# A change to a kernel

A Trainium2 kernel in raw Bass. Each change is traced through the code before it is run; then its result is given, and at the end why.

## The inputs

The reference program's inputs, by name, type and shape:

~~~text
x: float32 [8, 128, 128]
ctx_1024: float32 [8, 120, 128]
mask_BxSxS2_bf0: bool [8, 128, 120]
L0_attn_ln_g: float32 [128]
L0_attn_ln_b: float32 [128]
L0_attn_w_qkvb: float32 [128, 512]
L0_attn_b_qkvb: float32 [512]
L0_attn_w_out: float32 [128, 128]
L0_attn_b_out: float32 [128]
L0_xattn_Wq: float32 [128, 1024]
L0_xattn_Wk: float32 [128, 1024]
L0_xattn_Wv: float32 [128, 1024]
L0_xattn_Wr: float32 [128, 1024]
L0_xattn_ub_w: float32 [64]
L0_xattn_vb_w: float32 [64]
L0_xattn_head_w: float32 [128, 16]
L0_xattn_Wo: float32 [1024, 128]
L0_xattn_ln_g: float32 [128]
L0_xattn_ln_b: float32 [128]
L0_ffn_Wg: float32 [128, 8]
L0_ffn_W1: float32 [8, 128, 176]
L0_ffn_W2: float32 [8, 128, 176]
L0_ffn_W3: float32 [8, 176, 128]
L0_ffn_Ws1: float32 [128, 352]
L0_ffn_Ws2: float32 [128, 352]
L0_ffn_Ws3: float32 [352, 128]
~~~

## The kernel

This version passes the check below. Parts that the changes do not touch are left out, as marked.

~~~python
import concourse.bass as bass
from concourse import mybir
from contextlib import ExitStack
B, T, C = 8, 128, 128
NH, DH = 16, 8
CH = 16
NC = T // CH
J = 120
XH, DK = 16, 64
PAIRS = XH // 2
GB = 4
NG = B // GB
GT = GB * T
EXP, HID = 8, 176
REST = HID - 128
SHID = 352
HCH = EXP + EXP // 2 + 3
BANK = 512
LN_EPS = 1e-5
NORM_EPS = 1e-6
SCALE = float(C) ** -0.5
NEG = -2.0 ** 60
def layer(nc, x, ctxT, mask, w_qkvb, w_out, cols, rows, consts, Wq, Wk, WvT, WrT, Wo, head_w, rot_tab,
# ... lines 24 to 27 left out
    ALU = mybir.AluOpType
    ACT = mybir.ActivationFunctionType
    AX = mybir.AxisListType.X
    ctx = ExitStack()
    with ctx:
        def sb(name, shape, dt=fp32):
            return ctx.enter_context(nc.sbuf_tensor(name, shape, dt))
        def sem(name):
            return ctx.enter_context(nc.semaphore(name))
# ... lines 37 to 68 left out
        REGION = 19200
        region = sb("region", [128, REGION])
        at = [0]
        def cut(*shape, p=128):
            n = 1
            for s in shape:
                n *= s
            assert at[0] + n <= REGION, at[0] + n
            a = region[0:p, at[0]:at[0] + n]
            at[0] += n
            names = "abcd"[:len(shape)]
            if len(shape) == 1:
                return a
            return a.rearrange(f"p ({' '.join(names)}) -> p {' '.join(names)}",
                               **dict(zip(names, shape)))
        nT = cut(B * T)
# ... lines 85 to 100 left out
        VO = region[:, 0:XH * C].rearrange("p (q n) -> p q n", q=4)
        inv_x = vT
        attT = sq
        kk = xn.rearrange("p b t -> p (b t)")
        gT = kk
        at[0] = 0
        hqu = cut(4, GT)
# ... lines 108 to 117 left out
        def hid(i):
            return hid_head[:, i, :] if i < HCH - 3 else hqu[:, i - (HCH - 3), :]
        fT = sb("fT", [128, B * T])
        terms = sb("terms", [128, 2, B, 2 * DH + 2])
        upd = sb("upd", [128, 2, B])
        ps = ctx.enter_context(nc.psum_tensor("ps", [128, 8, BANK], fp32))
        ld = {n: sem("ld_" + n) for n in
              ["x0", "x1", "cols", "rows", "ident", "same", "sel", "wqkvb", "wout", "ctx", "Wk", "Wv", "Wq",
               "Wr", "Wo", "tail", "mask", "moe"]}
        var_ready = sem("var_ready")
        rs_ready = sem("rs_ready")
        xn_ready = sem("xn_ready")
        z_ready = sem("z_ready")
        zT_ps = sem("zT_ps")
        nT_ready = sem("nT_ready")
        k_ps = sem("k_ps")
        kT_ready = sem("kT_ready")
        sq_ready = sem("sq_ready")
        norm_ps = sem("norm_ps")
        norm_ready = sem("norm_ready")
        inv_spread = sem("inv_spread")
        inv_ps = sem("inv_ps")
        inv_used = sem("inv_used")
        small_ready = sem("small_ready")
        beta_ps = sem("beta_ps")
        beta_ready = sem("beta_ready")
        v_ps = sem("v_ps")
        v_ready = sem("v_ready")
        q_ps = sem("q_ps")
        q_ready = sem("q_ready")
        kk_ready = sem("kk_ready")
        kk_ps = sem("kk_ps")
        share_ready = sem("share_ready")
        values_ready = sem("values_ready")
        spread_ps = sem("spread_ps")
# ... lines 153 to 201 left out
        CTX_UNITS = [("k", g, p) for g in range(NG) for p in range(PAIRS)] + \
                    [("vo", 0, q) for q in range(4)] + \
                    [("v", b, q) for b in range(B) for q in range(4)]
        CTX_PARTS = (6, 12, 18, 24, 30, 35, 38, 39, 44, 47, len(CTX_UNITS))
        SCAN_OPS = 5
        CTX_LATE = T - 15
        TAIL = 8
        NU = NG * XH
        NP = NU // 2
        TURNED, SCORES, SCALED, TURN, VALUES = 1, 2, 3, 4, 5
        STEPS = NU + VALUES
        GATES_AT = (1, XH // 2)
        HALF = XH - 1 + VALUES
        POST_AT = {HALF + 1: (0, 1), HALF + 2: (2,), HALF + 3: (3, 4), HALF + 4: (5, 6), HALF + 5: (7, 8),
                   HALF + 6: (9,), HALF + 7: (10,)}
        Z3_AT = HALF + 8
        ROUTE_AT = Z3_AT + 1
        UP_FROM = NU + SCORES - 1
        UP_EARLY = STEPS - UP_FROM
        DOWN = (1, 2, 0)
        ROUTE_BESIDE = ((), (0, 1), (2, 3, 4, 5, 6, 7, 8), (9, 10, 11, 12))
        S_BANK, W_BANKS, HQ_BANK, PT_BANK, Y_BANK, MISC = 0, (2, 5), 3, 4, 6, 7
        def w_bank(k):
            return W_BANKS[k % 2]
        def quad(n):
            return 2 * (n // 8) + n % 2, (n % 8) // 2
        def up_bank(u):
            return 0 if u % 2 else 2
        def expert(m, e):
            return 2 * e + m - 1
        block = ctx.enter_context(nc.Block())
        @block.sync
        def _(sp):
            for h in range(2):
                sp.dma_start(xs[:, h * GB:(h + 1) * GB, :],
                             x[h * GB:(h + 1) * GB, :, :].rearrange("b t c -> t b c")).then_inc(ld[f"x{h}"], 16)
            sp.dma_start(ctxT_s, ctxT).then_inc(ld["ctx"], 16)
            sp.dma_start(Wk_s, Wk).then_inc(ld["Wk"], 16)
# ... lines 240 to 265 left out
        def _(pool):
            nc.gpsimd.memset(neg_half[:, :], -0.5).then_inc(pool_own, 1)
            pool.wait_ge(pool_own, 1)
            def inverse_roots(i, g):
                pool.wait_ge(var_ready, i + 1)
                nc.gpsimd.tensor_tensor(rs[:, g * GB:(g + 1) * GB], var[:, g * GB:(g + 1) * GB],
                                        neg_half[:, 0:GB], ALU.pow).then_inc(rs_ready, 1)
# ... lines 273 to 279 left out
            kv = kT.rearrange("p (b t) -> p b t", b=B)
            kkv = kk.rearrange("p (b t) -> p b t", b=B)
            nc.gpsimd.memset(kkv[:, :, T - 1:T], 0.0).then_inc(kk_ready, 1)
            nc.gpsimd.tensor_tensor(kkv[:, :, 0:T - 1], kv[:, :, 0:T - 1], kv[:, :, 1:T],
                                    ALU.mult).then_inc(kk_ready, 1)
            pool.wait_ge(ld["rows"], 16)
            nc.gpsimd.tensor_tensor(xs[:, :, :], xs[:, :, :],
# ... lines 287 to 289 left out
            for i in range(4, 6):
                inverse_roots(i, i % 2)
            for k in range(NU):
                pool.wait_ge(w_sines, k + 1)
                pool.wait_ge(w_cosines, k + 1)
# ... lines 295 to 302 left out
        def _(act):
            act.dma_start(cols_s[:, :], cols).then_inc(ld["cols"], 16)
            def ctx_out(i):
                kind, a, h = CTX_UNITS[i]
                act.wait_ge(ctxp_ps, i + 1)
                if kind == "k":
                    nc.scalar.activation(hk[:, a, h, :, :],
                                         ps[:, 4 + i % 3, 0:GB * J].rearrange("p (b j) -> p b j", b=GB),
                                         ACT.Copy).then_inc(ctxp_ev, 1)
                elif kind == "vo":
                    nc.scalar.activation(VO[:, h, :], ps[:, 4 + i % 3, :], ACT.Copy).then_inc(ctxp_ev, 1)
                else:
                    nc.scalar.activation(hvo[:, a, h, :], ps[0:J, 4 + i % 3, :], ACT.Copy).then_inc(ctxp_ev, 1)
            def ctx_part_out(part):
                for i in range(CTX_PARTS[part - 1], CTX_PARTS[part]):
                    ctx_out(i)
            for i in range(CTX_PARTS[0]):
                ctx_out(i)
            act.wait_ge(ld["cols"], 16)
            for h in range(2):
                act.wait_ge(zT_ps, h + 1)
                nc.scalar.activation(nT[:, h * GT:(h + 1) * GT], ps[:, h, :], ACT.Identity,
                                     scale=cols_s[:, 0:1], bias=cols_s[:, 1:2]).then_inc(nT_ready, 1)
            for h in range(2):
                act.wait_ge(k_ps, h + 1)
                nc.scalar.activation(sq[:, h * GT:(h + 1) * GT], ps[:, 2 + h, :], ACT.Square,
                                     bias=cols_s[:, 3:4]).then_inc(sq_ready, 1)
                nc.scalar.activation(kT[:, h * GT:(h + 1) * GT], ps[:, 2 + h, :], ACT.Identity,
                                     bias=cols_s[:, 3:4]).then_inc(kT_ready, 1)
            act.wait_ge(norm_ps, 1)
            nc.scalar.activation(inv[:, :], ps[:, 4, 0:B * NH], ACT.Sqrt).then_inc(norm_ready, 1)
            def spread_out(dst, c, u):
                act.wait_ge(spread_ps, 4 * c + u + 1)
                j = 4 * (u % 2)
                return nc.scalar.activation(
                    dst[:, c % 2, :, :, j:j + 4].rearrange("p t b j -> p j b t"),
                    ps[:, u, :].rearrange("p (j b t) -> p j b t", j=4, b=B), ACT.Copy).then_inc(spread_ev, 1)
            def last_column(dst, src, c):
                return nc.scalar.activation(dst[:, c % 2, :, :, DH].rearrange("p t b -> p b t"),
                                            src.rearrange("p (b t) -> p b t", b=B)[:, :, c * CH:(c + 1) * CH],
                                            ACT.Copy)
            def chunk_out(c):
                if c >= 2:
                    act.wait_ge(scan_done, c - 1)
                spread_out(kx, c, 0)
                spread_out(kx, c, 1)
                last_column(kx, gT, c)
                last_column(mx, vT, c).then_inc(kx_ready, 1)
                if c >= 2:
                    act.wait_ge(att_ps, c - 1)
                spread_out(qx, c, 2)
                spread_out(qx, c, 3)
            def att_out(c):
                act.wait_ge(att_ps, c + 1)
                nc.scalar.activation(attT.rearrange("p (b t) -> p b t", b=B)[:, :, c * CH:(c + 1) * CH],
                                     ps[:, 7, (c % 2) * B * CH:(c % 2 + 1) * B * CH]
                                     .rearrange("p (b t) -> p b t", b=B), ACT.Copy).then_inc(att_ev, 1)
            act.wait_ge(small_ready, 1)
            for h in range(2):
                act.wait_ge(beta_ps, h + 1)
                nc.scalar.activation(beta[:, h * GT:(h + 1) * GT], ps[:, 6 + h, :], ACT.Tanh,
                                     bias=small[:, 0:1], scale=0.5).then_inc(beta_ready, 1)
            spread_out(kx, 0, 0)
            spread_out(kx, 0, 1)
            for h in range(2):
                act.wait_ge(v_ps, h + 1)
                nc.scalar.activation(vT[:, h * GT:(h + 1) * GT], ps[:, 2 + h, :], ACT.Identity,
                                     bias=cols_s[:, 4:5]).then_inc(v_ready, 1)
            act.wait_ge(share_ready, 2)
            last_column(kx, gT, 0)
            act.wait_ge(values_ready, 1)
            last_column(mx, vT, 0).then_inc(kx_ready, 1)
            for h in range(2):
                act.wait_ge(q_ps, h + 1)
                nc.scalar.activation(qT[:, h * GT:(h + 1) * GT], ps[:, 6 + h, :], ACT.Identity,
                                     bias=cols_s[:, 2:3]).then_inc(q_ready, 1)
            spread_out(qx, 0, 2)
            spread_out(qx, 0, 3)
            act.wait_ge(relb_ps, 1)
            for r in range(2):
                nc.scalar.activation(relb[:, r:XH:2], ps[:, 6 + r, r:XH:2], ACT.Copy).then_inc(relb_ready, 1)
# ... lines 384 to 394 left out
            def queries_out(g):
                act.wait_ge(qnT_ps, g + 1)
                nc.scalar.activation(qT[:, g * GT:(g + 1) * GT], ps[:, MISC if g else W_BANKS[0], :],
                                     ACT.Copy).then_inc(qT_ready, 1)
            def hq_out(pair):
                act.wait_ge(hq_ps, pair + 1)
                if pair >= 4:
                    act.wait_ge(s_ps, 2 * (pair - 4) + 2)
                nc.scalar.activation(hqu[:, pair % 4, :], ps[:, HQ_BANK, :], ACT.Identity,
                                     scale=SCALE, bias=small[:, 1:2]).then_inc(hq_ev, 1)
            def swap(k):
                n = k % XH
                act.wait_ge(w_ps, k + 1)
                if k >= 2:
                    act.wait_ge(w_ready, k - 1)
                for r in (0, 64):
                    ins = nc.scalar.activation(wsw[r:r + 64, k % 2, :], ps[64 - r:128 - r, w_bank(k), :],
                                               ACT.Identity, bias=relb[64 - r:128 - r, n:n + 1])
                ins.then_inc(w_swapped, 1)
            def gates_out(g):
                b0, b1 = g * GB, (g + 1) * GB
                act.wait_ge(gate_ps, g + 1)
                nc.scalar.activation(gate[:, b0:b1, :], ps[:, MISC, b0 * XH:b1 * XH]
                                     .rearrange("p (b n) -> p b n", b=GB), ACT.Tanh, scale=0.5).then_inc(gate_t, 1)
            def exponentials(k):
                act.wait_ge(max_ready, k + 1)
                if k >= 4:
                    act.wait_ge(pT_ps, k - 3)
                for b in range(GB):
                    c = GB * k + b
                    ins = nc.scalar.activation(pbuf[:, k % 4, b, :], ps[:, S_BANK + k % 2, b * J:(b + 1) * J],
                                               ACT.Exp, bias=nmax[:, c:c + 1], accum_out=rsum[:, c:c + 1])
                ins.then_inc(p_ready, 1)
            def z3_out(g):
                act.wait_ge(z3T_ps, g + 1)
                nc.scalar.activation(qT[:, g * GT:(g + 1) * GT], ps[:, MISC, :], ACT.Copy).then_inc(z3T_ready, 1)
            def gate_act(g, i):
                u = g * HCH + i
                act.wait_ge(up_ps, u + 1)
                if u >= 3:
                    act.wait_ge(hid_ready, u - 2)
                nc.scalar.activation(gact[:, u % 3, :], ps[:, up_bank(u), :], ACT.Silu).then_inc(act_ready, 1)
            def route_exponentials(g):
                act.wait_ge(route_sub, g + 1)
                nc.scalar.activation(rt[:, 2, :, :], rt[:, 1, :, :], ACT.Exp).then_inc(route_exp, 1)
            nc.scalar.activation(ident_b[:, :], ident[:, :], ACT.Copy).then_inc(identb_ready, 1)
# ... lines 441 to 443 left out
            for s in range(STEPS):
                if s < NU:
                    swap(s)
                if SCORES <= s < NU + SCORES:
                    exponentials(s - SCORES)
                if s in GATES_AT:
                    gates_out(GATES_AT.index(s))
                if s % 2 == 0 and s // 2 + 1 < NP:
                    hq_out(s // 2 + 1)
                if s == Z3_AT:
# ... lines 454 to 465 left out
        def _(dve):
            count = [0]
            norms = [0]
            def own(ins):
                ins.then_inc(vec, 1)
                count[0] += 1
            def settle():
                dve.wait_ge(vec, count[0])
            def stats(src, b0, b1):
                for b in range(b0, b1):
                    own(nc.vector.bn_stats(st[:, b, :], src[:, b, :]))
            def aggregate(b0, b1):
                settle()
                for b in range(b0, b1):
                    own(nc.vector.bn_aggr(mv[:, b, :], st[:, b, :]))
            def variance(b0, b1):
                settle()
                nc.vector.tensor_scalar(var[:, b0:b1], mv[:, b0:b1, 1], LN_EPS, None, ALU.add).then_inc(var_ready, 1)
                norms[0] += 1
            def normalise(dst, src, b0, b1, n, ready=None):
                dve.wait_ge(rs_ready, n)
                for b in range(b0, b1):
                    ins = nc.vector.tensor_scalar(dst[:, b, :], src[:, b, :], mv[:, b, 0:1], rs[:, b:b + 1],
                                                  ALU.subtract, ALU.mult)
                    if ready is None:
                        own(ins)
                    else:
                        ins.then_inc(ready, 1)
            own(nc.vector.memset(hist[:, :, :, :], 0.0))
            own(nc.vector.memset(terms[:, :, :, :], 0.0))
            settle()
            own(nc.vector.memset(hist[:, :, :, DH], 1.0))
            for h in range(2):
                dve.wait_ge(ld[f"x{h}"], 16)
                stats(xs, h * GB, (h + 1) * GB)
                aggregate(h * GB, (h + 1) * GB)
                variance(h * GB, (h + 1) * GB)
            dve.wait_ge(ld["cols"], 16)
            nc.vector.tensor_scalar(small[:, 0:1], cols_s[:, 5:6], 0.5, None, ALU.mult)
            own(nc.vector.tensor_scalar(small[:, 1:2], cols_s[:, 6:7], SCALE, None, ALU.mult))
            own(nc.vector.tensor_tensor(small[:, 2:3], cols_s[:, 7:8], cols_s[:, 6:7], ALU.subtract))
            for h in range(2):
                normalise(xn, xs, h * GB, (h + 1) * GB, h + 1, xn_ready)
                dve.wait_ge(xn_ready, (h + 1) * GB)
                stats(xn, h * GB, (h + 1) * GB)
                aggregate(h * GB, (h + 1) * GB)
                variance(h * GB, (h + 1) * GB)
            nc.vector.tensor_scalar(small[:, 3:4], small[:, 2:3], SCALE, None, ALU.mult).then_inc(small_ready, 1)
            for h in range(2):
                normalise(z, xn, h * GB, (h + 1) * GB, h + 3, z_ready)
            dve.wait_ge(norm_ready, 1)
            own(nc.vector.tensor_scalar(inv[:, :], inv[:, :], NORM_EPS, None, ALU.max))
            settle()
            own(nc.vector.reciprocal(inv[:, :], inv[:, :]))
            settle()
            for h in range(2):
                nc.vector.tensor_copy(inv_x[:, h * GT:(h + 1) * GT].rearrange("p (n j) -> p n j", j=DH),
                                      inv[:, h * GB * NH:(h + 1) * GB * NH].unsqueeze(2)
                                      .to_broadcast([128, GB * NH, DH])).then_inc(inv_spread, 1)
            dve.wait_ge(beta_ready, 2)
            dve.wait_ge(inv_ps, 1)
            r = ps[:, 6:8, :].rearrange("p a n -> p (a n)")
            own(nc.vector.scalar_tensor_tensor(beta, beta, 1.0, r, ALU.add, ALU.mult))
            settle()
            nc.vector.scalar_tensor_tensor(fT[:, :], beta, -0.5, r, ALU.mult, ALU.mult).then_inc(inv_used, 1)
            dve.wait_ge(inv_used, 1)
            fv = fT[:, :].rearrange("p (b t) -> p b t", b=B)
            gv = gT.rearrange("p (b t) -> p b t", b=B)
            dve.wait_ge(kk_ps, 2)
            for h in range(2):
                nc.vector.tensor_tensor(gv[:, h * GB:(h + 1) * GB, 0:T - 1],
                                        ps[:, 4 + h, :].rearrange("p (b t) -> p b t", b=GB)[:, :, 0:T - 1],
                                        fv[:, h * GB:(h + 1) * GB, 1:T], ALU.mult).then_inc(share_ready, 1)
            own(nc.vector.memset(gv[:, :, T - 1:T], 0.0))
            dve.wait_ge(v_ready, 2)
            settle()
            nc.vector.scalar_tensor_tensor(vT, beta, 0.5, vT, ALU.mult, ALU.mult).then_inc(values_ready, 1)
            def reads(t):
                c, s = t // CH, t % CH
                dve.wait_ge(kx_ready, c + 1)
                ft = fT[:, :].rearrange("p (b t) -> p t b", b=B)[:, t, :]
                return nc.vector.tensor_tensor(mx[:, c % 2, s, :, 0:DH], kx[:, c % 2, s, :, 0:DH],
                                               ft.unsqueeze(2).to_broadcast([128, B, DH]), ALU.mult)
            def read_state(t, prev):
                return nc.vector.tensor_tensor(terms[:, (t - 1) % 2, :, DH + 1:], hist[:, prev % CH, :, :],
                                               mx[:, (t // CH) % 2, t % CH, :, :], ALU.mult)
            def update(t):
                return nc.vector.tensor_reduce(upd[:, t % 2, :], terms[:, (t - 1) % 2, :, DH:], AX, ALU.add)
            def attend(c, s0, s1):
                nc.vector.tensor_tensor(qx[:, c % 2, s0:s1, :, :], hist[:, s0:s1, :, 0:DH], qx[:, c % 2, s0:s1, :, :],
                                        ALU.mult).then_inc(scan_done, 1)
            own(reads(0))
            own(reads(1))
            settle()
            own(read_state(0, -1))
            settle()
            update(0).then_inc(scan_step, 1)
            for t in range(T):
                c, s = t // CH, t % CH
                done = SCAN_OPS * t + 1 - (1 if t == T - 1 else 0)
                if t + 2 < T:
                    reads(t + 2).then_inc(scan_step, 1)
                dve.wait_ge(scan_step, done)
                n = done + (1 if t + 2 < T else 0)
                nc.vector.tensor_tensor(terms[:, t % 2, :, 0:DH + 1], kx[:, c % 2, s, :, :],
                                        upd[:, t % 2, :].unsqueeze(2).to_broadcast([128, B, DH + 1]),
                                        ALU.mult).then_inc(scan_step, 1)
                if t < T - 1:
                    read_state(t + 1, t - 1).then_inc(scan_step, 1)
                dve.wait_ge(scan_step, n + 1)
                nc.vector.tensor_tensor(hist[:, t % CH, :, 0:DH], hist[:, (t - 1) % CH, :, 0:DH],
                                        terms[:, t % 2, :, 0:DH], ALU.add).then_inc(scan_step, 1)
                if t < T - 1:
                    dve.wait_ge(scan_step, n + 2)
# ... lines 580 to 606 left out
            def maximum(k):
                dve.wait_ge(s_ps, k + 1)
                nc.vector.tensor_reduce(nmax[:, GB * k:GB * k + GB],
                                        ps[:, S_BANK + k % 2, 0:GB * J].rearrange("p (b j) -> p b j", b=GB),
                                        AX, ALU.max, negate=True).then_inc(max_ready, 1)
            def denominators(k):
                dve.wait_ge(p_ready, k + 1)
                own(nc.vector.reciprocal(rden[:, k % 2, :], rsum[:, GB * k:GB * k + GB]))
            def gate_over_denominator(k):
                g, n = k // XH, k % XH
                settle()
                own(nc.vector.tensor_tensor(rden[:, k % 2, :], rden[:, k % 2, :],
                                            gate[:, g * GB:(g + 1) * GB, n], ALU.mult))
            def scale_rows(k):
                settle()
                nc.vector.tensor_tensor(pbuf[:, k % 4, :, :], pbuf[:, k % 4, :, :],
                                        rden[:, k % 2, :].unsqueeze(2).to_broadcast([128, GB, J]),
                                        ALU.mult).then_inc(p_scaled, 1)
            def table(i):
                return turn_s[:, i * T:(i + 1) * T].unsqueeze(1).to_broadcast([128, GB, T])
            def sines(k):
                n = k % XH
                dve.wait_ge(w_swapped, k + 1)
                if k >= 4:
                    dve.wait_ge(s_ps, k - 3)
                nc.vector.scalar_tensor_tensor(wrot[:, k % 4, :].rearrange("p (b i) -> p b i", b=GB),
                                               ps[:, w_bank(k), :].rearrange("p (b i) -> p b i", b=GB),
                                               relb[:, n:n + 1], table(0), ALU.add, ALU.mult).then_inc(w_sines, 1)
            def cosines(k):
                v = wsw[:, k % 2, :].rearrange("p (b i) -> p b i", b=GB)
                nc.vector.tensor_tensor(v, v, table(1), ALU.mult).then_inc(w_cosines, 1)
            def turned_out(k):
                dve.wait_ge(pT_ps, k + 1)
                if k >= 4:
                    dve.wait_ge(y_ps, k - 3)
                nc.vector.tensor_copy(pT[:, k % 4, :, :], ps[0:J, PT_BANK, :].rearrange("p (b i) -> p b i", b=GB)
                                      ).then_inc(pT_ready, 1)
            def post(g, stage):
# ... lines 645 to 670 left out
                elif stage == 9:
                    variance(b0, b1)
                else:
                    normalise(qn, xs, b0, b1, 8 + 2 * g, z3_ready)
            POST = 11
            def logits(g):
                dve.wait_ge(route_ps, g + 1)
                nc.vector.tensor_copy(rt[:, 0, :, :], ps[:, MISC, 0:GB * EXP].rearrange("p (b e) -> p b e", b=GB)
                                      ).then_inc(logits_ready, 1)
            def route(g, stage):
# ... lines 681 to 695 left out
                elif stage in (3, 4, 5):
                    d = 1 << (stage - 3)
                    a, b_ = (6, 7) if stage != 4 else (7, 6)
                    own(nc.vector.tensor_copy(rt[:, b_, :, 0:d], rt[:, a, :, 0:d]))
                    own(nc.vector.tensor_tensor(rt[:, b_, :, d:EXP], rt[:, a, :, d:EXP],
# ... lines 701 to 719 left out
            ROUTE = 13
            def hidden(g, i):
                u = g * HCH + i
                dve.wait_ge(act_ready, u + 1)
                if i == 0 and g:
                    dve.wait_ge(down_ps, g * GB * 3)
                nc.vector.tensor_tensor(hid(i), gact[:, u % 3, :], ps[:, up_bank(u) + 1, :],
                                        ALU.mult).then_inc(hid_ready, 1)
            def experts_sum(b):
                for part, m in enumerate(DOWN):
# ... lines 730 to 738 left out
                    for e in range(4):
# ... lines 740 to 745 left out
                        if e == 3:
                            ins.then_inc(down_used, 1)
                        else:
                            own(ins)
            def attended(g):
                b0, b1 = g * GB, (g + 1) * GB
                dve.wait_ge(y_ps, (g + 1) * XH)
                nc.vector.tensor_tensor(qn[:, b0:b1, :], qn[:, b0:b1, :],
                                        ps[:, Y_BANK, :].rearrange("p (b c) -> p b c", b=GB),
                                        ALU.add).then_inc(y_ready, 1)
            dve.wait_ge(ld["tail"], 48)
            dve.wait_ge(relb_ready, 2)
            for s in range(STEPS):
                k = s - SCALED
                scaling = 0 <= k < NU
                if scaling and k % XH == 0:
                    g = k // XH
                    dve.wait_ge(gate_t, g + 1)
                    own(nc.vector.tensor_scalar(gate[:, g * GB:(g + 1) * GB, :], gate[:, g * GB:(g + 1) * GB, :],
                                                0.5, 0.5, ALU.mult, ALU.add))
                if TURNED <= s < NU + TURNED:
                    sines(s - TURNED)
                if scaling:
                    denominators(k)
                if scaling:
                    gate_over_denominator(k)
                if TURNED <= s < NU + TURNED:
                    cosines(s - TURNED)
                if scaling:
                    scale_rows(k)
                if SCORES <= s < NU + SCORES:
                    maximum(s - SCORES)
                if TURN <= s < NU + TURN:
                    turned_out(s - TURN)
                if s == HALF:
                    attended(0)
                for stage in POST_AT.get(s, ()):
                    post(0, stage)
                if s == ROUTE_AT:
                    logits(0)
                for stage in (2 * (s - ROUTE_AT - 1), 2 * (s - ROUTE_AT - 1) + 1):
                    if 0 <= stage < ROUTE:
                        route(0, stage)
# ... lines 789 to 806 left out
            for b in range(GB, B):
                experts_sum(b)
        @block.tensor
        def _(pe):
            def ctx_project(i):
# ... lines 812 to 815 left out
                if kind == "k":
                    nc.tensor.matmul(ps[:, bank, 0:GB * J], Wk_s[:, h * 128:(h + 1) * 128],
                                     ctxT_s[:, a * GB:(a + 1) * GB, :], start=True, stop=True).then_inc(ctxp_ps, 1)
                elif kind == "vo":
                    for n in range(XH):
# ... lines 821 to 823 left out
                        r = 64 * (n % 2)
                        ins = nc.tensor.matmul(ps[:, bank, place * C:(place + 1) * C], WvT_s[r:r + 64, n // 2, :],
                                               Wo_s[r:r + 64, n // 2, :], start=True, stop=True)
                    ins.then_inc(ctxp_ps, 1)
                else:
                    nc.tensor.matmul(ps[0:J, bank, :], ctxT_s[:, a, :], VO[:, h, :],
                                     start=True, stop=True).then_inc(ctxp_ps, 1)
            def ctx_part(part):
                for i in range(CTX_PARTS[part - 1] if part else 0, CTX_PARTS[part]):
                    ctx_project(i)
            pe.wait_ge(ld["ctx"], 16)
# ... lines 835 to 838 left out
            for b in range(B):
                pe.wait_ge(z_ready, b + 1)
                ins = nc.tensor.transpose(ps[:, b // GB, (b % GB) * T:(b % GB + 1) * T], z[:, b, :], ident[:, :])
                if b % GB == GB - 1:
                    ins.then_inc(zT_ps, 1)
            pe.wait_ge(ld["wqkvb"], 16)
            def project(m, bank, done):
                for h in range(2):
                    pe.wait_ge(nT_ready, h + 1)
                    nc.tensor.matmul(ps[:, bank + h, :], wqkvb_s[:, m * C:(m + 1) * C], nT[:, h * GT:(h + 1) * GT],
                                     start=True, stop=True).then_inc(done, 1)
            def spread(c, u):
                src = kT if u < 2 else qT[:, :]
                n = B * CH
                for j in range(4):
                    ins = nc.tensor.matmul(
                        ps[:, u, j * n:(j + 1) * n], sel[:, 4 * (u % 2) + j, :],
                        src.rearrange("p (b t) -> p b t", b=B)[:, :, c * CH:(c + 1) * CH],
                        start=True, stop=True)
                ins.then_inc(spread_ps, 1)
            def spread_chunk(c):
                for u in range(4):
                    pe.wait_ge(spread_ev, 4 * c + u - 3)
                    spread(c, u)
            def head_sums(src, ready, bank, done):
                for h in range(2):
                    pe.wait_ge(ready, h + 1)
                    nc.tensor.matmul(ps[:, bank + h, :], same_head[:, :], src[:, h * GT:(h + 1) * GT],
                                     start=True, stop=True).then_inc(done, 1)
            project(1, 2, k_ps)
            project(3, 6, beta_ps)
            pe.wait_ge(ld["same"], 16)
            pe.wait_ge(sq_ready, 2)
            for b in range(B):
                ins = nc.tensor.matmul(ps[:, 4, b * NH:(b + 1) * NH], sq[:, b * T:(b + 1) * T],
                                       same_head[:, :].rearrange("p (h j) -> p h j", j=DH)[:, :, 0],
                                       start=True, stop=True)
            ins.then_inc(norm_ps, 1)
            pe.wait_ge(ld["sel"], 16)
            pe.wait_ge(kT_ready, 2)
            spread(0, 0)
            spread(0, 1)
            pe.wait_ge(beta_ready, 2)
            for b in range(B):
                pe.wait_ge(inv_spread, b // GB + 1)
                ins = nc.tensor.matmul(ps[:, 6 + b // GB, (b % GB) * T:(b % GB + 1) * T],
                                       inv_x[:, b * C:(b + 1) * C],
                                       ident[:, :], start=True, stop=True)
            ins.then_inc(inv_ps, 1)
            pe.wait_ge(norm_ready, 1)
            pe.wait_ge(kk_ready, 2)
            head_sums(kk, kk_ready, 4, kk_ps)
            project(2, 2, v_ps)
            pe.wait_ge(inv_used, 1)
            project(0, 6, q_ps)
            pe.wait_ge(v_ready, 2)
            pe.wait_ge(q_ready, 2)
            spread(0, 2)
            spread(0, 3)
            def attend(c):
                cuts = (0, CH) if c < NC - 1 else (0, CH - TAIL, CH)
                if c >= 1:
                    pe.wait_ge(att_ev, c)
                o = ps[:, 7, (c % 2) * B * CH:(c % 2 + 1) * B * CH].rearrange("p (b t) -> p b t", b=B)
                for part in range(len(cuts) - 1):
                    if part:
                        ctx_part(NC + 1)
                    pe.wait_ge(scan_done, c + 1 + part)
                    t0, t1 = cuts[part], cuts[part + 1]
                    for j in range(DH):
                        ins = nc.tensor.matmul(o[:, :, t0:t1], wout_s,
                                               qx[:, c % 2, t0:t1, :, j].rearrange("p t b -> p b t"),
                                               start=(j == 0), stop=(j == DH - 1))
                ins.then_inc(att_ps, 1)
            pe.wait_ge(ld["Wr"], 16)
            pe.wait_ge(small_ready, 1)
            for n in range(XH):
                r = 64 * (n % 2)
                ins = nc.tensor.matmul(ps[:, 6 + n % 2, n:n + 1], WrT_s[r:r + 64, n // 2, :], small[r:r + 64, 3:4],
                                       start=True, stop=True)
            ins.then_inc(relb_ps, 1)
            spread_chunk(1)
            pe.wait_ge(ld["Wv"], 16)
            pe.wait_ge(ld["wout"], 16)
            pe.wait_ge(relb_ready, 2)
            pe.wait_ge(share_ready, 2)
            pe.wait_ge(ld["Wo"], 16)
            ctx_part(1)
            for c in range(NC - 2):
                attend(c)
                spread_chunk(c + 2)
                ctx_part(c + 2)
            attend(NC - 2)
            pe.wait_ge(scan_step, SCAN_OPS * CTX_LATE)
            ctx_part(NC)
            attend(NC - 1)
            pe.wait_ge(att_ev, NC)
            pe.wait_ge(spread_ev, 4 * NC)
            for b in range(B):
                ins = nc.tensor.transpose(ps[:, b // GB, (b % GB) * C:(b % GB + 1) * C],
                                          attT[:, b * T:(b + 1) * T], ident[:, :])
                if b % GB == GB - 1:
# ... lines 941 to 943 left out
            def queries(g):
                for bl in range(GB):
                    pe.wait_ge(qn_ready, g * GB + bl + 1)
                    ins = nc.tensor.transpose(ps[:, MISC if g else W_BANKS[0], bl * T:(bl + 1) * T],
                                              qn[:, g * GB + bl, :], ident[:, :])
                ins.then_inc(qnT_ps, 1)
            def hq_project(pair):
                g, p = pair // PAIRS, pair % PAIRS
                if pair:
                    pe.wait_ge(hq_ev, pair)
                nc.tensor.matmul(ps[:, HQ_BANK, :], Wq_s[:, p * 128:(p + 1) * 128],
                                 qT[:, g * GT:(g + 1) * GT], start=True, stop=True).then_inc(hq_ps, 1)
            def relative(k):
                n, r = k % XH, 64 * (k % 2)
                pe.wait_ge(hq_ev, k // 2 + 1)
                if k >= 2:
                    pe.wait_ge(w_swapped, k - 1)
                    pe.wait_ge(w_sines, k - 1)
                nc.tensor.matmul(ps[:, w_bank(k), :], WrT_s[r:r + 64, n // 2, :], hqu[r:r + 64, (k // 2) % 4, :],
                                 start=True, stop=True).then_inc(w_ps, 1)
            def scores(k):
# ... lines 965 to 967 left out
                if k >= 2:
                    pe.wait_ge(p_ready, k - 1)
                nc.tensor.matmul(ps[:, bank, 0:GB * J], ident_b[:, :], maskadd[:, g * GB:(g + 1) * GB, :],
                                 start=True, stop=False)
                for bl in range(GB):
                    tok = slice(bl * T, (bl + 1) * T)
                    nc.tensor.matmul(ps[:, bank, bl * J:(bl + 1) * J], wrot[:, k % 4, tok], turn_s[:, 2 * T:],
                                     start=False, stop=False)
                    ins = nc.tensor.matmul(ps[:, bank, bl * J:(bl + 1) * J], hqu[r:r + 64, (k // 2) % 4, tok],
                                           hk[r:r + 64, g, n // 2, bl, :],
                                           start=False, stop=(bl == GB - 1))
                ins.then_inc(s_ps, 1)
            def turn(k):
                pe.wait_ge(p_scaled, k + 1)
                if k:
                    pe.wait_ge(pT_ready, k)
                for bl in range(GB):
                    ins = nc.tensor.transpose(ps[0:J, PT_BANK, bl * T:(bl + 1) * T], pbuf[:, k % 4, bl, :],
                                              ident[:, :])
                ins.then_inc(pT_ps, 1)
            def values(k):
                g, n = k // XH, k % XH
                q, place = quad(n)
                pe.wait_ge(pT_ready, k + 1)
                if g and n == 0:
                    pe.wait_ge(y_ready, g)
                for bl in range(GB):
                    ins = nc.tensor.matmul(ps[:, Y_BANK, bl * C:(bl + 1) * C], pT[:, k % 4, bl, :],
                                           hvo[:, g * GB + bl, q, place * C:(place + 1) * C],
                                           start=(n == 0 and bl == 0), stop=(n == XH - 1 and bl == GB - 1))
                ins.then_inc(y_ps, 1)
            def gates(g):
                if g:
                    pe.wait_ge(gate_t, g)
                for b in range(g * GB, (g + 1) * GB):
                    ins = nc.tensor.matmul(ps[:, MISC, b * XH:(b + 1) * XH], qT[:, b * T:(b + 1) * T], hw_s[:, :],
                                           start=True, stop=True)
                ins.then_inc(gate_ps, 1)
            def turn_z3(g):
                for bl in range(GB):
                    pe.wait_ge(z3_ready, g * GB + bl + 1)
                    ins = nc.tensor.transpose(ps[:, MISC, bl * T:(bl + 1) * T], qn[:, g * GB + bl, :], ident[:, :])
                ins.then_inc(z3T_ps, 1)
            def route(g):
                pe.wait_ge(z3T_ready, g + 1)
                for bl in range(GB):
                    b = g * GB + bl
                    ins = nc.tensor.matmul(ps[:, MISC, bl * EXP:(bl + 1) * EXP], qT[:, b * T:(b + 1) * T], Wg_s[:, :],
                                           start=True, stop=True)
                ins.then_inc(route_ps, 1)
            def up(g, i):
                u = g * HCH + i
                if u >= 2:
                    pe.wait_ge(hid_ready, u - 1)
                if u == 1:
                    pe.wait_ge(p_ready, NU)
                bank = up_bank(u)
                nc.tensor.matmul(ps[:, bank, :], W1_s[:, i, :], qT[:, g * GT:(g + 1) * GT],
                                 start=True, stop=True)
                nc.tensor.matmul(ps[:, bank + 1, :], W2_s[:, i, :], qT[:, g * GT:(g + 1) * GT],
                                 start=True, stop=True).then_inc(up_ps, 1)
            def down(g):
                pe.wait_ge(hid_ready, (g + 1) * HCH - 3)
                for bl in range(GB):
                    if g == 0 and bl == 1:
                        pe.wait_ge(logits_ready, 1)
                        turn_z3(1)
                    if g == 0 and bl == 2:
                        route(1)
                    b = g * GB + bl
                    tok = slice(bl * T, (bl + 1) * T)
                    for part, m in enumerate(DOWN):
# ... lines 1040 to 1043 left out
                        if m == 0:
                            pe.wait_ge(hid_ready, (g + 1) * HCH)
                            for s in range(3):
                                r = 128 if s < 2 else SHID - 256
                                ins = nc.tensor.matmul(ps[:, bank, 0:C], hid(12 + s)[0:r, tok],
                                                       W3_s[0:r, 12 + s, :], start=(s == 0), stop=(s == 2))
# ... lines 1050 to 1068 left out
            for s in range(STEPS):
# ... lines 1070 to 1088 left out
                if s == UP_FROM:
                    pe.wait_ge(ld["moe"], 48)
                    pe.wait_ge(w_swapped, NU)
                    pe.wait_ge(w_sines, NU)
                if s >= UP_FROM:
                    up(0, s - UP_FROM)
# ... lines 1095 to 1103 left out
    def heads(w):
        return np.ascontiguousarray(w.reshape(C, DK, XH).transpose(0, 2, 1).reshape(C, XH * DK))
    def by_pair(w):
        return np.ascontiguousarray(w.reshape(DK, PAIRS, 2, C).transpose(2, 0, 1, 3).reshape(128, PAIRS, C))
# ... lines 1108 to 1118 left out
    def up(w, ws):
        o = np.zeros((C, HCH, 128), np.float32)
        o[:, :EXP] = w[:, :, :128].transpose(1, 0, 2)
        for e in range(EXP):
            r = 64 * (e % 2)
            o[:, EXP + e // 2, r:r + REST] = w[e, :, 128:]
        o[:, 12] = ws[:, 0:128]
        o[:, 13] = ws[:, 128:256]
        o[:, 14, :SHID - 256] = ws[:, 256:]
        return o
# ... lines 1129 to 1153 left out
def kernel(**inputs):
# ... lines 1155 to 1161 left out
    for name, a in laid.items():
        a = np.ascontiguousarray(a)
        arrays[f"in_{name}"] = a
        args.append(nc.dram_tensor(f"in_{name}", a.shape, mb.dt.from_np(a.dtype), kind="ExternalInput").ap())
    args.append(nc.dram_tensor("out", (B, T, C), mb.dt.float32, kind="ExternalOutput").ap())
# ... lines 1167 to 1170 left out
~~~

## The check

Each version is built for the chip and then run in the instruction-level simulator with its race detector on. The run must end, and the outputs must be finite and agree with the reference within bounds. A version can fail by a data race, a semaphore race, a deadlock, NaN or inf, wrong values, a read of memory that it has not written, or a refusal by the build. The simulator fills memory that was never written with NaN and refuses most reads of bytes that still belong to an earlier tile. The race detector takes semaphore waits and drains, with what follows from them, as order. Queue order serves between TensorE's matmuls and transposes, except in the row-tile case below; on another engine it does not order a compute instruction's write after an earlier compute instruction's read, whatever the distance. It also counts as data races, when nothing orders them, two engines on one PSUM bank and 32-partition quadrant, reads included; two matmuls from different row tiles of one tiling mode into one bank and quadrant; and two Pool instructions in which different Q7 cores both read or both write the same 16 partitions, the cores being counted from each operand's start partition. A wait on an engine's compute instruction covers its earlier compute instructions. Most reads of SBUF or PSUM bytes last written under another tensor's name are refused, padding included.

## Change 1, to the kernel above

~~~diff
--- before.py
+++ after.py
@@ -133,6 +133,8 @@
         k_ps = sem("k_ps")
         kT_ready = sem("kT_ready")
         sq_ready = sem("sq_ready")
+        zero_ready = sem("zero_ready")
+        table_ready = sem("table_ready")
         norm_ps = sem("norm_ps")
         norm_ready = sem("norm_ready")
         inv_spread = sem("inv_spread")
@@ -221,6 +223,10 @@
         DOWN = (1, 2, 0)
         ROUTE_BESIDE = ((), (0, 1), (2, 3, 4, 5, 6, 7, 8), (9, 10, 11, 12))
         S_BANK, W_BANKS, HQ_BANK, PT_BANK, Y_BANK, MISC = 0, (2, 5), 3, 4, 6, 7
+        def turned(s):
+            if s == SCORES:
+                return (s - TURNED, s)
+            return (s - TURNED,) if TURNED <= s < NU + TURNED and s != SCORES + TURNED else ()
         def w_bank(k):
             return W_BANKS[k % 2]
         def quad(n):
@@ -316,6 +322,8 @@
             def ctx_part_out(part):
                 for i in range(CTX_PARTS[part - 1], CTX_PARTS[part]):
                     ctx_out(i)
+            act.wait_ge(zero_ready, 1)
+            nc.scalar.activation(upd[:, 0, 0:1], terms[:, 0, 0, 0:1], ACT.Sqrt).then_inc(table_ready, 1)
             for i in range(CTX_PARTS[0]):
                 ctx_out(i)
             act.wait_ge(ld["cols"], 16)
@@ -327,6 +335,7 @@
                 act.wait_ge(k_ps, h + 1)
                 nc.scalar.activation(sq[:, h * GT:(h + 1) * GT], ps[:, 2 + h, :], ACT.Square,
                                      bias=cols_s[:, 3:4]).then_inc(sq_ready, 1)
+            for h in range(2):
                 nc.scalar.activation(kT[:, h * GT:(h + 1) * GT], ps[:, 2 + h, :], ACT.Identity,
                                      bias=cols_s[:, 3:4]).then_inc(kT_ready, 1)
             act.wait_ge(norm_ps, 1)
@@ -492,8 +501,9 @@
                     else:
                         ins.then_inc(ready, 1)
             own(nc.vector.memset(hist[:, :, :, :], 0.0))
-            own(nc.vector.memset(terms[:, :, :, :], 0.0))
+            nc.vector.memset(terms[:, :, :, :], 0.0).then_inc(zero_ready, 1)
             settle()
+            dve.wait_ge(zero_ready, 1)
             own(nc.vector.memset(hist[:, :, :, DH], 1.0))
             for h in range(2):
                 dve.wait_ge(ld[f"x{h}"], 16)
@@ -524,7 +534,7 @@
                                       .to_broadcast([128, GB * NH, DH])).then_inc(inv_spread, 1)
             dve.wait_ge(beta_ready, 2)
             dve.wait_ge(inv_ps, 1)
-            r = ps[:, 6:8, :].rearrange("p a n -> p (a n)")
+            r = ps[:, 4:6, :].rearrange("p a n -> p (a n)")
             own(nc.vector.scalar_tensor_tensor(beta, beta, 1.0, r, ALU.add, ALU.mult))
             settle()
             nc.vector.scalar_tensor_tensor(fT[:, :], beta, -0.5, r, ALU.mult, ALU.mult).then_inc(inv_used, 1)
@@ -534,7 +544,7 @@
             dve.wait_ge(kk_ps, 2)
             for h in range(2):
                 nc.vector.tensor_tensor(gv[:, h * GB:(h + 1) * GB, 0:T - 1],
-                                        ps[:, 4 + h, :].rearrange("p (b t) -> p b t", b=GB)[:, :, 0:T - 1],
+                                        ps[:, 6 + h, :].rearrange("p (b t) -> p b t", b=GB)[:, :, 0:T - 1],
                                         fv[:, h * GB:(h + 1) * GB, 1:T], ALU.mult).then_inc(share_ready, 1)
             own(nc.vector.memset(gv[:, :, T - 1:T], 0.0))
             dve.wait_ge(v_ready, 2)
@@ -559,6 +569,7 @@
             settle()
             own(read_state(0, -1))
             settle()
+            dve.wait_ge(table_ready, 1)
             update(0).then_inc(scan_step, 1)
             for t in range(T):
                 c, s = t // CH, t % CH
@@ -763,14 +774,18 @@
                     dve.wait_ge(gate_t, g + 1)
                     own(nc.vector.tensor_scalar(gate[:, g * GB:(g + 1) * GB, :], gate[:, g * GB:(g + 1) * GB, :],
                                                 0.5, 0.5, ALU.mult, ALU.add))
-                if TURNED <= s < NU + TURNED:
-                    sines(s - TURNED)
+                turn_now = turned(s)
+                for unit in turn_now[:1]:
+                    sines(unit)
                 if scaling:
                     denominators(k)
                 if scaling:
                     gate_over_denominator(k)
-                if TURNED <= s < NU + TURNED:
-                    cosines(s - TURNED)
+                for unit in turn_now[:1]:
+                    cosines(unit)
+                for unit in turn_now[1:]:
+                    sines(unit)
+                    cosines(unit)
                 if scaling:
                     scale_rows(k)
                 if SCORES <= s < NU + SCORES:
@@ -866,7 +881,6 @@
                     nc.tensor.matmul(ps[:, bank + h, :], same_head[:, :], src[:, h * GT:(h + 1) * GT],
                                      start=True, stop=True).then_inc(done, 1)
             project(1, 2, k_ps)
-            project(3, 6, beta_ps)
             pe.wait_ge(ld["same"], 16)
             pe.wait_ge(sq_ready, 2)
             for b in range(B):
@@ -874,22 +888,23 @@
                                        same_head[:, :].rearrange("p (h j) -> p h j", j=DH)[:, :, 0],
                                        start=True, stop=True)
             ins.then_inc(norm_ps, 1)
+            project(3, 6, beta_ps)
             pe.wait_ge(ld["sel"], 16)
             pe.wait_ge(kT_ready, 2)
             spread(0, 0)
-            spread(0, 1)
-            pe.wait_ge(beta_ready, 2)
+            pe.wait_ge(norm_ready, 1)
             for b in range(B):
                 pe.wait_ge(inv_spread, b // GB + 1)
-                ins = nc.tensor.matmul(ps[:, 6 + b // GB, (b % GB) * T:(b % GB + 1) * T],
+                ins = nc.tensor.matmul(ps[:, 4 + b // GB, (b % GB) * T:(b % GB + 1) * T],
                                        inv_x[:, b * C:(b + 1) * C],
                                        ident[:, :], start=True, stop=True)
             ins.then_inc(inv_ps, 1)
-            pe.wait_ge(norm_ready, 1)
+            pe.wait_ge(beta_ready, 2)
             pe.wait_ge(kk_ready, 2)
-            head_sums(kk, kk_ready, 4, kk_ps)
+            head_sums(kk, kk_ready, 6, kk_ps)
+            spread(0, 1)
             project(2, 2, v_ps)
-            pe.wait_ge(inv_used, 1)
+            pe.wait_ge(share_ready, 2)
             project(0, 6, q_ps)
             pe.wait_ge(v_ready, 2)
             pe.wait_ge(q_ready, 2)
@@ -921,7 +936,7 @@
             pe.wait_ge(ld["Wv"], 16)
             pe.wait_ge(ld["wout"], 16)
             pe.wait_ge(relb_ready, 2)
-            pe.wait_ge(share_ready, 2)
+            pe.wait_ge(inv_used, 1)
             pe.wait_ge(ld["Wo"], 16)
             ctx_part(1)
             for c in range(NC - 2):
~~~

### Trace

1. Hunks in order.
   - Two semaphores are added, `zero_ready` and `table_ready`.
   - `turned(s)` is a new schedule helper for the turn units.
   - ACT gets a wait on `zero_ready` and a one-column Sqrt from `terms[:, 0, 0, 0:1]` into `upd[:, 0, 0:1]`.
   - The ACT loop over `sq` and `kT` is split in two (banks 2, 3).
   - The `terms` memset increments `zero_ready` instead of `vec`, and DVE waits for it.
   - `r` moves from banks 6, 7 to banks 4, 5.
   - The `gv` source moves from banks 4, 5 to banks 6, 7.
   - DVE waits `table_ready` before `update(0)`.
   - The DVE step loop uses `turn_now`.
   - On PE, `project(3, 6, beta_ps)` follows the norm matmuls, the `inv_x` matmuls go to 4, 5, `head_sums(kk...)` goes to 6, 7, and `spread(0, 1)` follows it. The waits on `inv_used`, `share_ready`, `norm_ready` and `beta_ready` move.

2. New ACT Sqrt. Is its input written? `nc.vector.memset(terms[:, :, :, :], 0.0).then_inc(zero_ready, 1)` writes all of `terms`, and ACT waits for 1. The result is sqrt(0) = 0, finite. Both operands are fp32 SBUF, and the call has the form of the existing norm Sqrt. Can a later DVE write overtake the read of `terms` slot 0? `read_state(0, -1)` writes slot (0-1)%2 = 1. The first write to slot 0 is the t = 0 product, issued after `dve.wait_ge(table_ready, 1)`. The same wait precedes `update(0)`, which writes `upd[:, 0, :]`. Both hazards are ordered.

3. The lost `own` on the memset. After it, `settle()` waits `vec` >= 1, the hist memset, and `dve.wait_ge(zero_ready, 1)` covers the terms memset. The count is kept by `own` itself, so later values shift by one on both sides. `hist[:, :, :, DH]` is overwritten only after both waits. `zero_ready` and `table_ready` each have one increment and a target of 1, so no other increment can meet either wait. Does ACT wait on DVE and DVE on ACT in a cycle? The memset is at the head of DVE's stream with no wait before it, so no.

4. Split ACT loop. `sq` for h = 0, 1 waits `k_ps` 1, 2, then both `kT` activations run without a wait. The earlier `act.wait_ge(k_ps, 2)` covers both banks. PE now passes `sq_ready` 2 while ACT still reads banks 2, 3, but its norm matmuls write bank 4 and `project(3, 6)` writes 6, 7. The next writer of 2, 3 is `project(2, 2, v_ps)`, behind `pe.wait_ge(kT_ready, 2)`. No collision there.

5. Bank 6 before `project(3, 6)`. The first six context units use 4+i%3 = 4, 5, 6. ACT evacuates them before the nT activations, and `project` waits `nT_ready`, an ACT increment later than those `ctx_out` calls. The wait covers them. Bank 4 for the norm matmuls is likewise covered by `sq_ready` 2.

6. `inv_x` into banks 4, 5. Bank 4 is read by ACT's Sqrt into `inv`. The line `pe.wait_ge(norm_ready, 1)` now stands before the inv loop, so that read is over. Bank 5 had only context units, already evacuated. The data is guarded by `inv_spread` 1 for b = 0..3 and 2 for b = 4..7. DVE reads `ps[:, 4:6, :]` after `inv_ps` 1 and `beta_ready` 2; each instruction has one PSUM tensor, the other being `beta`. With `project(3)` now after the norm, `inv_x` may be written while `project(3)` still reads `nT`. `project(2)` reads `nT` after `inv_x` anyway, so the two buffers cannot share bytes.

7. `kk` sums into banks 6, 7. The earlier reader is ACT's Tanh over `ps[:, 6 + h, :]`. `pe.wait_ge(beta_ready, 2)` now precedes the head sums, so the Tanh is over. DVE reads 6+h after `dve.wait_ge(kk_ps, 2)` and writes `gv`, which shares bytes with `kk`; `kk_ps` 2 also means PE has read `kk`. The next writers of 6, 7 are the q projections, after `pe.wait_ge(share_ready, 2)`, both DVE reads. That is the right replacement for `inv_used` there.

8. When are banks 4, 5 written next? `ctx_part(1)` starts with unit 6 at bank 4, after `inv_used` 1, and `share_ready` 2 had already covered the second read of `r`. Its bank 6 units are behind `relb_ready` 2. The relb matmuls into 6, 7 are behind `q_ready` 2. The swapped waits lose nothing.

9. `spread(0, 1)` moved. It writes bank 1, last read by ACT's nT, covered by `kT_ready` 2. Does this delay make a cycle? ACT runs Sqrt, Tanh twice, then waits `spread_ps` 1 and 2, then v. PE before `spread(0, 1)` needs `inv_spread` (DVE after `norm_ready`), `beta_ready` (ACT before the spreads) and `kk_ready` (Pool). The Pool multiply reads `kT`, whose activations precede the Sqrt. Nothing needs `spread_ev`. For q, `share_ready` 2 needs `inv_ps`, `beta_ready` and `kk_ps`, and does not need v; v then lets `values_ready` follow. ACT waits `share_ready` 2 and `values_ready` 1 before q, and both come from DVE without q. The chain is acyclic. `vT` overwrites `inv_x` after `v_ps`, later in PE order than the inv matmuls that read it.

10. `turned(s)`, with SCORES 2, TURNED 1, NU 32. s = 0: (). s = 1: (0,). s = 2: (1, 2). s = 3: (). s = 4: (3,). s = 17: (16,). s = 32: (31,). s = 33 and later: (). Each unit 0..31 appears once, ascending, so `w_sines` and `w_cosines` still count units.

11. Can unit 2 on DVE at s = 2 deadlock? `sines(2)` waits `w_swapped` 3. ACT's `swap(2)` is the first item of its step 2, before `exponentials(0)`, which waits on `maximum(0)` at the end of DVE's step 2. `swap(2)` needs `w_ps` 3 and `w_ready` 1. The latter comes from Pool after unit 0's sines and cosines, issued at DVE s = 1. `relative(2)` needs `hq_ev` 2 (ACT step 0), `w_swapped` 1 and `w_sines` 1. The PE step body (lines 1070 to 1088) and the head of `scores` are left out; `scores` waits on `p_ready` only from k = 2, so `scores(0)` on either side of `relative(2)` asks nothing that the printed lines place after DVE's `sines(2)`. Step 3 then needs `p_ready` 1, produced once `maximum(0)` has run; `swap(3)` needs `w_ready` 2 and `relative(3)` needs `w_sines` 2, both already issued.

12. Buffers for unit 2. `sines(2)` writes `wrot` slot 2, unused before. `cosines(2)` works in `wsw` slot 0, rewritten by `swap(2)` only after `w_ready` 1, so Pool's reading of unit 0 is over. `cosines(2)` follows `sines(2)`, whose `w_swapped` 3 wait covers it. Bank 2 is read by ACT then DVE with that same wait between. At s = 4, `sines(3)` and `cosines(3)` keep their old places around `denominators(1)`.

13. Weighing. No fault was reached. The riskiest new access is the kk sums written over Tanh's banks 6, 7, closed by `pe.wait_ge(beta_ready, 2)`, and next the early `sines(2)`, closed by ACT's order of `swap` before `exponentials`. The remaining doubt is the unprinted PE step body. The forecast is a pass.

Verdict before the run: it passes the check (chance of passing: 90 in 100).

### Result

The version passed the check.

## Why change 1 passed

A near version failed with a data race:

~~~text
RaceCondition: Single-core race (core 0)
READ(region) without proper synchronization with prior op WRITE(region) which is Pool instruction #13, but this READ is only synchronized with Pool instructions through #12.
Prior Instruction I-111 :  PL TensorTensor out=[dt.float32@region_set+9856:[[19200, 128], [128, 8], [1, 127]]] in=[dt.float32@region_set+11904:[[19200, 128], [128, 8], [1, 127]], dt.float32@region_set+11905:[[19200, 128], [128, 8], [1, 127]]] op=AluOpType.mult  update:S[kk_ready]++1
[cut]
~~~

From that version to this one (the hunks that bear on the fault; 8 others are left out):

~~~diff
--- before.py
+++ after.py
@@ -895,5 +901,7 @@
             ins.then_inc(inv_ps, 1)
             pe.wait_ge(beta_ready, 2)
+            pe.wait_ge(kk_ready, 2)
             head_sums(kk, kk_ready, 6, kk_ps)
+            spread(0, 1)
             project(2, 2, v_ps)
             pe.wait_ge(share_ready, 2)
~~~

The tightest place is the read of `kk` by `head_sums(kk, kk_ready, 6, kk_ps)`. Pool increments `kk_ready` twice. The first is a memset of only `kkv[:, :, T - 1:T]`; the second is the multiply that fills columns 0 to T - 2 of every batch. `head_sums` waits `pe.wait_ge(ready, h + 1)`, so its first matmul alone asks for 1, which is met by the memset, while it reads 512 columns, 508 of which the multiply writes. The line `pe.wait_ge(kk_ready, 2)` before the call closes this; it stood before the call in the kernel before the change too, and this change keeps it between `beta_ready` and the call.

The near version lacks that line. Its message names the missing producer: the Pool multiply, instruction #13, updating `kk_ready`, with the read synchronized only through #12, which is likely the memset. The reader is cut from the message; the h = 0 matmul of `head_sums` is the likely one. The rule comes from the code and the check: a semaphore value that compute instructions raise orders the instructions whose increments it needs, the earlier compute instructions on their engine, and what follows from the waits and drains passed there, but not that engine's later instructions, so a wait met by the memset does not cover the multiply that follows it. The Trainium skill's overview page says engines run in parallel and synchronize only through semaphores, so queue position on PE gives no order against Pool.

On a chip. No chip run of this version is shown, and a pass in the simulator leaves that open.

The trace in hindsight. The forecast was right. 

The near version's fault was not tested: step 7 treated banks 6, 7 and the later `gv` write, and step 9 named `kk_ready` only in a search for a cycle. No step asked which increment fills `kk`, or noticed that `head_sums` itself waits for 1 first. Steps 4 to 9 did close the bank moves and the reordered waits, and steps 10 to 12 the early unit 2. Step 11 leaned on the left-out PE step body and head of `scores`; the pass settles that no deadlock occurs there. It also settles that the moved `inv_used`, `share_ready` and `norm_ready` waits suffice for the simulator.

To carry over. When a matmul helper that waits for a count of h + 1 is moved, check which instruction supplies each increment: if the first one fills only an edge of the buffer, a wait that covers every write of the bytes read must come before the first read.
